# First raw-engine version of the two-layer cross-attention and LoRA feed-forward kernel, with hand-placed SBUF and hand-written semaphores

A Trainium2 kernel in raw Bass, reviewed for correctness before it was run.

## The reference

~~~python
import numpy as np
import jax
import jax.numpy as jnp
def _softmax(x, axis=-1):
    return jax.nn.softmax(x, axis=axis)
def _gelu(x):
    return jax.nn.gelu(x, approximate=True)
def _silu(x):
    return jax.nn.silu(x)
def _sigmoid(x):
    return jax.nn.sigmoid(x)
def _layernorm(x, axis=-1, eps=1e-05):
    m = jnp.mean(x, axis=axis, keepdims=True)
    v = jnp.var(x, axis=axis, keepdims=True)
    return (x - m) / jnp.sqrt(v + eps)
def _scatter_add(tgt, idx, src, axis=0):
    return tgt.at[idx].add(src)
def _segment_sum(src, seg, n):
    return jax.ops.segment_sum(src, seg, n)
kernel_name = 'mk_xattn_ffn_d2_seqx_r4_e4c340'
def setup_inputs(seed: int=0):
    np.random.seed(seed)
    _w = jnp.asarray
    def _rec_inputs():
        import jax
        import jax.numpy as jnp
        _rk = jax.random.key(seed)
        x = -0.000125 + 0.9999 * jax.random.normal(jax.random.fold_in(_rk, 1), (2, 512, 1024), jnp.float32)
        _lenS = 512 - jax.random.randint(jax.random.fold_in(_rk, 7), (2,), 0, max(1, 512 // 4) + 1, jnp.int32)
        _lenS2 = 1024 - jax.random.randint(jax.random.fold_in(_rk, 8), (2,), 0, max(1, 1024 // 4) + 1, jnp.int32)
        _ctx_4096P = jax.random.normal(jax.random.fold_in(_rk, 11), (2, 16, 1024), jnp.float32)
        _ctx_4096c = jax.random.dirichlet(jax.random.fold_in(_rk, 511), 0.3 * jnp.ones((16,), jnp.float32), (2, 1024))
        _ctx_4096t = jnp.einsum('bsk,bkd->bsd', _ctx_4096c, _ctx_4096P)
        _ctx_4096t = _ctx_4096t * jax.lax.rsqrt(jnp.mean(jnp.square(_ctx_4096t)) + 1e-12) * 0.953939
        ctx_4096 = -5.72187e-05 + 0.999849 * (_ctx_4096t + 0.3 * jax.random.normal(jax.random.fold_in(_rk, 611), (2, 1024, 1024), jnp.float32))
        return (x, ctx_4096)
    x, ctx_4096 = _rec_inputs()
    def _L0_xattn_setup():
        import jax, jax.numpy as jnp
        import numpy as np
        QMIN = 0.0
        QMAX = 255.0
        def fake_quant(x, scale, zp):
            s = scale.reshape(())
            z = zp.reshape(())
            q = jnp.clip(jnp.round(x / s + z), QMIN, QMAX)
            return (q - z) * s
        key = jax.random.key(seed)
        k1, k2 = jax.random.split(key)
        B, M, K, N = (4, 512, 1024, 1024)
        x1 = jax.random.normal(k1, (B, M, K), dtype=jnp.float32)
        x2 = jax.random.normal(k2, (B, K, N), dtype=jnp.float32)
        x1_scale = jnp.full((1,), 8.0 / 255.0, dtype=jnp.float32)
        x1_zp = jnp.full((1,), 128.0, dtype=jnp.float32)
        x2_scale = jnp.full((1,), 8.0 / 255.0, dtype=jnp.float32)
        x2_zp = jnp.full((1,), 128.0, dtype=jnp.float32)
        return {'x1': x1, 'x2': x2, 'x1_scale': x1_scale, 'x1_zp': x1_zp, 'x2_scale': x2_scale, 'x2_zp': x2_zp}
    _L0_xattn_all = _L0_xattn_setup()
    _L0_xattn_in = {k: v for k, v in _L0_xattn_all.items() if k in ('x1_scale', 'x1_zp', 'x2_scale', 'x2_zp')}
    del _L0_xattn_all
    def _L0_ffn_setup():
        import jax, jax.numpy as jnp
        import numpy as np
        B, S, D_IN, D_OUT = (2, 512, 1024, 1024)
        E, K, R = (8, 2, 16)
        SCALING = 32.0 / 16.0
        key = jax.random.key(seed)
        ks = jax.random.split(key, 6)
        x = jax.random.normal(ks[0], (B, S, D_IN), dtype=jnp.float32)
        gate_w = jax.random.normal(ks[1], (E, D_IN), dtype=jnp.float32) * 0.02
        base_w = jax.random.normal(ks[2], (D_OUT, D_IN), dtype=jnp.float32) * 0.02
        base_b = jax.random.normal(ks[3], (D_OUT,), dtype=jnp.float32) * 0.02
        lora_A = jax.random.normal(ks[4], (E, R, D_IN), dtype=jnp.float32) * 0.02
        lora_B = jax.random.normal(ks[5], (E, D_OUT, R), dtype=jnp.float32) * 0.02
        return {'x': x, 'gate_w': gate_w, 'base_w': base_w, 'base_b': base_b, 'lora_A': lora_A, 'lora_B': lora_B}
    _L0_ffn_all = _L0_ffn_setup()
    _L0_ffn_in = {k: v for k, v in _L0_ffn_all.items() if k in ('gate_w', 'base_w', 'base_b', 'lora_A', 'lora_B')}
    del _L0_ffn_all
    def _L1_xattn_setup():
        import jax, jax.numpy as jnp
        import numpy as np
        key = jax.random.key(seed)
        k1, k2 = jax.random.split(key)
        B, Lq, Lk, D = (16, 256, 512, 1024)
        query = jax.random.normal(k1, (B, Lq, D), dtype=jnp.float32)
        key_t = jax.random.normal(k2, (B, Lk, D), dtype=jnp.float32)
        return {'query': query, 'key': key_t}
    _L1_xattn_all = _L1_xattn_setup()
    _L1_xattn_in = {k: v for k, v in _L1_xattn_all.items() if k in ()}
    del _L1_xattn_all
    def _L1_ffn_setup():
        import jax, jax.numpy as jnp
        import numpy as np
        B_, S, D_IN, D_OUT = (4, 512, 1024, 1024)
        N, RANK, ALPHA = (8, 16, 32)
        SCALE = ALPHA / RANK
        key = jax.random.key(seed)
        kx, ka, kb, kw, kbias = jax.random.split(key, 5)
        x = jax.random.normal(kx, (B_, S, D_IN), dtype=jnp.float32)
        lora_A = jax.random.normal(ka, (N, RANK, D_IN), dtype=jnp.float32) * (1.0 / np.sqrt(D_IN))
        lora_B = jax.random.normal(kb, (N, D_OUT, RANK), dtype=jnp.float32) * (1.0 / np.sqrt(RANK))
        W = jax.random.normal(kw, (D_OUT, D_IN), dtype=jnp.float32) * (1.0 / np.sqrt(D_IN))
        bias = jax.random.normal(kbias, (D_OUT,), dtype=jnp.float32) * 0.01
        lora_weights = jnp.full((N,), 1.0 / N, dtype=jnp.float32)
        return {'x': x, 'lora_A': lora_A, 'lora_B': lora_B, 'W': W, 'bias': bias, 'lora_weights': lora_weights}
    _L1_ffn_all = _L1_ffn_setup()
    _L1_ffn_in = {k: v for k, v in _L1_ffn_all.items() if k in ('lora_A', 'lora_B', 'W', 'bias', 'lora_weights')}
    del _L1_ffn_all
    return {'x': x, 'ctx_4096': ctx_4096, 'L0_xattn_x1_scale': _L0_xattn_in['x1_scale'], 'L0_xattn_x1_zp': _L0_xattn_in['x1_zp'], 'L0_xattn_x2_scale': _L0_xattn_in['x2_scale'], 'L0_xattn_x2_zp': _L0_xattn_in['x2_zp'], 'L0_ffn_gate_w': _L0_ffn_in['gate_w'], 'L0_ffn_base_w': _L0_ffn_in['base_w'], 'L0_ffn_base_b': _L0_ffn_in['base_b'], 'L0_ffn_lora_A': _L0_ffn_in['lora_A'], 'L0_ffn_lora_B': _L0_ffn_in['lora_B'], 'L1_ffn_lora_A': _L1_ffn_in['lora_A'], 'L1_ffn_lora_B': _L1_ffn_in['lora_B'], 'L1_ffn_W': _L1_ffn_in['W'], 'L1_ffn_bias': _L1_ffn_in['bias'], 'L1_ffn_lora_weights': _L1_ffn_in['lora_weights']}
def reference(x, ctx_4096, L0_xattn_x1_scale, L0_xattn_x1_zp, L0_xattn_x2_scale, L0_xattn_x2_zp, L0_ffn_gate_w, L0_ffn_base_w, L0_ffn_base_b, L0_ffn_lora_A, L0_ffn_lora_B, L1_ffn_lora_A, L1_ffn_lora_B, L1_ffn_W, L1_ffn_bias, L1_ffn_lora_weights):
    import jax
    import jax.numpy as jnp
    def _L0_xattn_ref(x1, x2, x1_scale, x1_zp, x2_scale, x2_zp):
        import jax, jax.numpy as jnp
        import numpy as np
        QMIN = 0.0
        QMAX = 255.0
        def fake_quant(x, scale, zp):
            s = scale.reshape(())
            z = zp.reshape(())
            q = jnp.clip(jnp.round(x / s + z), QMIN, QMAX)
            return (q - z) * s
        q1 = fake_quant(x1, x1_scale, x1_zp)
        q2 = fake_quant(x2, x2_scale, x2_zp)
        return jnp.matmul(q1, q2)
    def _L0_ffn_ref(x, gate_w, base_w, base_b, lora_A, lora_B):
        import jax, jax.numpy as jnp
        import numpy as np
        B, S, D_IN, D_OUT = (2, 512, 1024, 1024)
        E, K, R = (8, 2, 16)
        SCALING = 32.0 / 16.0
        gate_logits = jnp.einsum('bsd,ed->bse', x, gate_w)
        weights, selected = jax.lax.top_k(gate_logits, K)
        weights = jax.nn.softmax(weights.astype(jnp.float32), axis=2).astype(x.dtype)
        result = jnp.einsum('bsd,od->bso', x, base_w) + base_b
        w_full = jnp.sum(jax.nn.one_hot(selected, E, dtype=x.dtype) * weights[..., None], axis=2)
        low = jnp.einsum('bsd,erd->ebsr', x, lora_A)
        lora_out = jnp.einsum('ebsr,eor,bse->bso', low, lora_B, w_full)
        result = result + SCALING * lora_out
        return result
    def _L1_xattn_ref(query, key):
        import jax, jax.numpy as jnp
        import numpy as np
        a = jnp.einsum('bqd,bkd->bqk', query, key)
        e = jax.nn.softmax(a, axis=-1)
        c = jnp.einsum('bqk,bkd->bqd', e, key)
        return c
    def _L1_ffn_ref(x, lora_A, lora_B, W, bias, lora_weights):
        import jax, jax.numpy as jnp
        import numpy as np
        B_, S, D_IN, D_OUT = (4, 512, 1024, 1024)
        N, RANK, ALPHA = (8, 16, 32)
        SCALE = ALPHA / RANK
        h = jnp.einsum('bsd,nrd->nbsr', x, lora_A)
        coef = (SCALE * lora_weights)[:, None, None]
        lora_out = jnp.einsum('nbsr,nor->bso', h, lora_B * coef)
        base = jnp.einsum('bsd,od->bso', x, W) + bias
        return base + lora_out
    x = x + _L0_xattn_ref(_layernorm(x, axis=-1), ctx_4096, L0_xattn_x1_scale, L0_xattn_x1_zp, L0_xattn_x2_scale, L0_xattn_x2_zp)
    x = x + _L0_ffn_ref(_layernorm(x, axis=-1), L0_ffn_gate_w, L0_ffn_base_w, L0_ffn_base_b, L0_ffn_lora_A, L0_ffn_lora_B)
    x = x + _L1_xattn_ref(_layernorm(x, axis=-1), ctx_4096)
    x = x + _L1_ffn_ref(_layernorm(x, axis=-1), L1_ffn_lora_A, L1_ffn_lora_B, L1_ffn_W, L1_ffn_bias, L1_ffn_lora_weights)
    return x
_drawn_inputs = setup_inputs
def setup_inputs(seed=0):
    import zlib
    import numpy as np
    out = dict(_drawn_inputs(seed))
    spreads = {'L1_ffn_lora_weights': (0.125, 0.6)}
    factors = {'L0_ffn_gate_w': 8.0,
     'L0_ffn_base_b': 64.0,
     'L0_ffn_lora_A': 8.0,
     'L0_ffn_lora_B': 8.0,
     'L1_ffn_bias': 64.0}
    for name, (base, spread) in spreads.items():
        noise = np.random.default_rng([zlib.crc32(name.encode()), seed]).standard_normal(out[name].shape)
        drawn = base * np.exp(spread * noise) if base else spread * noise
        out[name] = jnp.asarray(drawn.astype(out[name].dtype))
    for name, factor in factors.items():
        out[name] = (out[name] * factor).astype(out[name].dtype)
    return out
~~~

## The kernel

A first version; none has passed the check yet.

The kernel runs forty jobs (two batches, five matmul stages, four row tiles) as one software pipeline over all five engines. While PE multiplies job n, VectorE and ScalarE normalise, quantise, transpose-evacuate and split the rows of job n+1, and the next weight matrices stream through a three-slot `raw` ring. The quantised product uses exact bf16 integers with row and column corrections, and the other products use three float32r passes over high and low halves. SBUF is packed by hand with overlays, and every cross-engine dependency is a counted semaphore.

~~~python
from concourse import mybir
from contextlib import ExitStack
F32 = mybir.dt.float32
F32R = mybir.dt.float32r
BF16 = mybir.dt.bfloat16
U32 = mybir.dt.uint32
ALU = mybir.AluOpType
ACT = mybir.ActivationFunctionType
AX = mybir.AxisListType
def two_layer_kernel(nc, x, ctx, ctx_t, q_scalars, gate_t, w0_t, b0, a0_t, bb0_t, a1_t, bb1_t, w1_t, b1, lora_w, out):
    P = nc.NUM_PARTITIONS
    BATCHES, ROWS, D = x.shape
    KT = D // P
    TILES = ROWS // P
    HALF = D // 2
    KH = KT // 2
    EXPERTS, RANK = 8, 16
    ER = EXPERTS * RANK
    TOP = 2
    SCALING = 2.0
    EPS = 1e-5
    QMAX = 255.0
    MID = 128.0
    MAGIC = 12582912.0
    QMM, FFN0, QK, PV, FFN1 = STAGES = range(5)
    JOBS = len(STAGES) * TILES
    RAW = 3
    def job(b, s, t):
        return JOBS * b + TILES * s + t
    def stage_of(n):
        b, r = divmod(n, JOBS)
        return b, r // TILES, r % TILES
    def row_no(n):
        b, s, t = stage_of(n)
        return (JOBS - TILES) * b + TILES * (s - 1) + t
    def tile_no(n):
        b, _, t = stage_of(n)
        return TILES * b + t
    def lora_no(n):
        b, s, t = stage_of(n)
        return 2 * TILES * b + TILES * (s == FFN1) + t
    def norm_no(n):
        b, s, t = stage_of(n)
        return (JOBS - TILES) * b + TILES * (s if s < PV else s - 1) + t
    def add_no(n):
        b, s, t = stage_of(n)
        return 3 * TILES * b + TILES * {QMM: 0, FFN0: 1, FFN1: 2}[s] + t
    N = JOBS * BATCHES
    has_lora = lambda s: s in (FFN0, FFN1)
    PER_WINDOW = {QMM: (("lora0a",), ("lora0b",), (), ()),
                  FFN0: (3, 3, 2, 0), QK: (3, 3, 2, 0), PV: (3, 3, 2, 0), FFN1: (4, 4, 4, 4)}
    MATRIX = {FFN0: ["kt"] * KT, QK: ["v"] * KT, PV: ["w1"] * KT, FFN1: ["q2"] * KT + ["w0"] * KT}
    units = []
    for b in range(BATCHES):
        for s in STAGES:
            todo = [(m, i % KT) for i, m in enumerate(MATRIX.get(s, []))]
            if s == FFN1 and b == BATCHES - 1:
                todo = []
            for t in range(TILES):
                n = job(b, s, t)
                if s == QMM:
                    units += [(n, m, b, 0) for m in PER_WINDOW[s][t]]
                    continue
                take, todo = todo[:PER_WINDOW[s][t]], todo[PER_WINDOW[s][t]:]
                units += [(n, m, b + (s == FFN1), k) for m, k in take]
                if s == QK and t == TILES - 1:
                    units += [(n, "lora1a", b, 0), (n, "lora1b", b, 0)]
    unit_no = {(m, b, k): u for u, (_, m, b, k) in enumerate(units)}
    window_units = {n: [u for u, w in enumerate(units) if w[0] == n] for n in range(-1, N)}
    es = ExitStack()
    with es:
        at = [(nc.sbuf_base + 31) // 32 * 32]
        size = {F32: 4, F32R: 4, BF16: 2, U32: 4}
        def place(name, shape, dt, over=None):
            if over is None:
                over = at[0]
                n = size[dt]
                for d in shape[1:]:
                    n *= d
                at[0] += (n + 31) // 32 * 32
            return es.enter_context(nc.sbuf_tensor_at(name, shape, dt, offset=over)) if False else \
                nc.alloc_sbuf_tensor_at(name, shape, dt, offset=over), over
        x_sb, _ = place("x_sb", [P, TILES, D], F32)
        r0_hi, _ = place("r0_hi", [P, KT, D], F32R)
        r0_lo, _ = place("r0_lo", [P, KT, D], F32R)
        r1_hi, r1_hi_at = place("r1_hi", [P, KT, D], F32R)
        r1_lo, r1_lo_at = place("r1_lo", [P, KT, D], F32R)
        first_ctx, _ = place("first_ctx", [P, KT, D], F32, over=r1_hi_at)
        first_w0, _ = place("first_w0", [P, KT, D], F32, over=r1_lo_at)
        rt_hi, _ = place("rt_hi", [P, 2, KT, P], F32R)
        rt_lo, rt_lo_at = place("rt_lo", [P, 2, KT, P], F32R)
        q1_t = [place(f"q1_t{i}", [P, KT, P], BF16, over=rt_lo_at + i * KT * P * 4)[0] for i in range(2)]
        e_sb, e_at = place("e_sb", [P, TILES, D], F32)
        q2, _ = place("q2", [P, KT, D], BF16, over=e_at)
        rows, _ = place("rows", [P, 2, D], F32)
        q1, q1_at = place("q1", [P, 2, D], BF16)
        over_q1 = q1_at + D * 2
        lowt_hi, _ = place("lowt_hi", [P, P], F32R, over=over_q1)
        lowt_lo, _ = place("lowt_lo", [P, P], F32R, over=over_q1 + 512)
        low_s, _ = place("low_s", [P, ER], F32, over=over_q1 + 1024)
        raw, _ = place("raw", [P, RAW, D], F32)
        a_hi, _ = place("a_hi", [P, KT, ER + EXPERTS], F32R)
        a_lo, _ = place("a_lo", [P, KT, ER + EXPERTS], F32R)
        bb_hi, _ = place("bb_hi", [P, D], F32R)
        bb_lo, _ = place("bb_lo", [P, D], F32R)
        vec, _ = place("vec", [P, D], F32)
        ident, _ = place("ident", [P, P], F32)
        ident16, _ = place("ident16", [P, P], BF16)
        ones16, _ = place("ones16", [P, P], BF16)
        gate_raw, _ = place("gate_raw", [P, KT, EXPERTS], F32)
        low, _ = place("low", [P, ER + EXPERTS], F32)
        small, _ = place("small", [P, 112], F32)
        idx, _ = place("idx", [P, 8], U32)
        free = [0]
        def cols(n=1):
            free[0] += n
            assert free[0] <= 112
            return small[:, free[0] - n:free[0]]
        s1, z1, s2, z2 = scal = cols(), cols(), cols(), cols()
        inv_s1, inv_s2, s12 = cols(), cols(), cols()
        row_f, col_f, col_add, d2 = cols(), cols(), cols(), cols()
        stats, mv = cols(12), cols(2 * TILES)
        var_eps, rstd = cols(TILES), cols(TILES)
        minus_half, coef, coef_raw = cols(), cols(), cols()
        q1_sum, row_term = cols(TILES), cols(TILES)
        neg_max, e_sum, e_inv = cols(2), cols(TILES), cols(TILES)
        top, gap, gap_exp, gap_den, top_w, idx_f = cols(8), cols(), cols(), cols(), cols(TOP), cols(TOP)
        expert_no, one_hot, expert_w = cols(EXPERTS), cols(TOP * EXPERTS), cols(EXPERTS)
        acc = es.enter_context(nc.psum_tensor("acc", [P, 2, D], F32))
        tp = es.enter_context(nc.psum_tensor("tp", [P, 2, HALF], F32))
        low_ps = es.enter_context(nc.psum_tensor("low_ps", [P, HALF], F32))
        lowt_ps = es.enter_context(nc.psum_tensor("lowt_ps", [P, HALF], F32))
        sem = lambda name: es.enter_context(nc.semaphore(name))
        scalars_in = sem("scalars_in")
        x_in = [sem(f"x_in{t}") for t in range(TILES)]
        first_ctx_in = [sem(f"first_ctx_in{k}") for k in range(KT)]
        first_w0_in = [sem(f"first_w0_in{k}") for k in range(KT)]
        raw_in = [sem(f"raw_in{i}") for i in range(RAW)]
        gate_in = sem("gate_in")
        bias_in = sem("bias_in")
        out_done = [sem(f"out_done{t}") for t in range(TILES)]
        consts_ready = sem("consts_ready")
        pool_step = sem("pool_step")
        rstd_ready = sem("rstd_ready")
        x_added = sem("x_added")
        dve_step = sem("dve_step")
        scalars_ready = sem("scalars_ready")
        var_ready = sem("var_ready")
        rows_ready = sem("rows_ready")
        q1_rounded = sem("q1_rounded")
        row_term_ready = sem("row_term_ready")
        lo_done = sem("lo_done")
        first_lo = sem("first_lo")
        unit_lo = sem("unit_lo")
        gate_lo = sem("gate_lo")
        acc_free = sem("acc_free")
        col_term_ready = sem("col_term_ready")
        max_ready = sem("max_ready")
        gap_ready = sem("gap_ready")
        low_ready = sem("low_ready")
        lowt_lo_done = sem("lowt_lo_done")
        act_step = sem("act_step")
        first_hi = sem("first_hi")
        unit_hi = sem("unit_hi")
        gate_hi = sem("gate_hi")
        q1_ready = sem("q1_ready")
        x_row_added = sem("x_row_added")
        hi_done = sem("hi_done")
        exp_done = sem("exp_done")
        gap_exp_ready = sem("gap_exp_ready")
        lowt_hi_done = sem("lowt_hi_done")
        tr_done = sem("tr_done")
        acc_done = sem("acc_done")
        low_done = sem("low_done")
        lowt_done = sem("lowt_done")
        colsum_done = sem("colsum_done")
        dest = {"kt": (r1_hi, r1_lo), "v": (r0_hi, r0_lo), "w1": (r1_hi, r1_lo), "w0": (r0_hi, r0_lo)}
        def unit_dest(m, k):
            if m in dest:
                return dest[m][0][:, k, :], dest[m][1][:, k, :]
            if m in ("lora0a", "lora1a"):
                return a_hi[:, :, 0:ER], a_lo[:, :, 0:ER]
            return bb_hi[:, :], bb_lo[:, :]
        def unit_raw(u):
            m, slot = units[u][1], raw[:, u % RAW, :]
            if m in ("lora0a", "lora1a"):
                return slot.rearrange("p (k e) -> p k e", k=KT)
            return slot
        def unit_source(m, b, k):
            r = slice(k * P, (k + 1) * P)
            return {"kt": ctx_t[b, r, :], "v": ctx[b, r, :], "q2": ctx[b, r, :], "w1": w1_t[r, :], "w0": w0_t[r, :],
                    "lora0a": a0_t, "lora0b": bb0_t, "lora1a": a1_t, "lora1b": bb1_t}[m]
        def last_reader(m, b):
            if m in ("lora0a", "lora0b", "kt"):
                return job(b - 1, FFN1, TILES - 1) if b else None
            if m in ("v", "lora1a", "lora1b"):
                return job(b, FFN0, TILES - 1)
            if m == "w1":
                return job(b, QK, TILES - 1)
            return job(b - 1, PV, TILES - 1)
        block = es.enter_context(nc.Block())
        @block.sync
        def _(sp):
            for dst, src in zip(scal, q_scalars):
                sp.dma_start(dst, src.partition_broadcast(P)).then_inc(scalars_in, 16)
            sp.dma_start(coef_raw, lora_w).then_inc(scalars_in, 16)
            sp.dma_start(x_sb[:, 0, :], x[0, 0:P, :]).then_inc(x_in[0], 16)
            for k in range(KT):
                sp.dma_start(first_ctx[:, k, :], ctx[0, k * P:(k + 1) * P, :]).then_inc(first_ctx_in[k], 16)
            for t in range(1, TILES):
                sp.dma_start(x_sb[:, t, :], x[0, t * P:(t + 1) * P, :]).then_inc(x_in[t], 16)
            sp.dma_start(gate_raw[:, :, :], gate_t).then_inc(gate_in, 16)
            for k in range(KT):
                sp.dma_start(first_w0[:, k, :], w0_t[k * P:(k + 1) * P, :]).then_inc(first_w0_in[k], 16)
            for u, (_, m, b, k) in enumerate(units):
                if u >= RAW:
                    sp.wait_ge(unit_lo, u - RAW + 1)
                sp.dma_start(raw[:, u % RAW, :], unit_source(m, b, k)).then_inc(raw_in[u % RAW], 16)
        @block.gpsimd
        def _(pool):
            steps = [0]
            def own(ins):
                steps[0] += 1
                ins.then_inc(pool_step, 1)
                pool.wait_ge(pool_step, steps[0])
            own(nc.gpsimd.memset(ident[:, :], 0.0))
            own(nc.gpsimd.affine_select(out=ident[:, :], in_=ident[:, :], compare_op=ALU.not_equal, fill=1.0,
                                        base=0, pattern=[[-1, P]], channel_multiplier=1))
            nc.gpsimd.tensor_copy(ident16[:, :], ident[:, :])
            nc.gpsimd.memset(ones16[:, :], 1.0)
            nc.gpsimd.memset(minus_half, -0.5)
            for e in range(EXPERTS):
                last = nc.gpsimd.memset(expert_no[:, e:e + 1], float(e))
            own(last)
            nc.gpsimd.memset(top_w, 0.0).then_inc(consts_ready, 1)
            def inverse_deviation(n):
                t = stage_of(n)[2]
                pool.wait_ge(var_ready, norm_no(n) + 1)
                nc.gpsimd.tensor_tensor(out=rstd[:, t:t + 1], in0=var_eps[:, t:t + 1], in1=minus_half,
                                        op=ALU.pow).then_inc(rstd_ready, 1)
            def add_vector(n):
                b, s, t = stage_of(n)
                if s == QMM:
                    pool.wait_ge(x_row_added, tile_no(n) + 1)
                    pool.wait_ge(col_term_ready, b + 1)
                else:
                    pool.wait_ge(rows_ready, row_no(n) + 1)
                    pool.wait_ge(bias_in, 16 * (2 * b + (1 if s == FFN0 else 2)))
                nc.gpsimd.tensor_tensor(out=x_sb[:, t, :], in0=x_sb[:, t, :], in1=vec[:, :],
                                        op=ALU.add).then_inc(x_added, 1)
            inverse_deviation(0)
            for n in range(-1, N):
                b, s, t = stage_of(n)
                if n >= 1 and stage_of(n - 1)[1] in (QMM, FFN0, PV):
                    inverse_deviation(n - 1 + TILES)
                nxt = n + 1
                if nxt < N and stage_of(nxt)[1] in (QMM, FFN0, FFN1):
                    add_vector(nxt)
                if n + 2 < N and n + 2 >= 1 and stage_of(n + 2)[1] == QMM:
                    inverse_deviation(n + 2)
        @block.vector
        def _(dve):
            steps = [0]
            def own(ins):
                steps[0] += 1
                ins.then_inc(dve_step, 1)
                dve.wait_ge(dve_step, steps[0])
            def norm_stats(n):
                t = stage_of(n)[2]
                st = stats.rearrange("p (h c) -> p h c", h=2)
                nc.vector.bn_stats(out=st[:, 0, :], in_=x_sb[:, t, 0:HALF])
                own(nc.vector.bn_stats(out=st[:, 1, :], in_=x_sb[:, t, HALF:D]))
                own(nc.vector.bn_aggr(out=mv[:, 2 * t:2 * t + 2], in_=st))
                nc.vector.tensor_scalar(var_eps[:, t:t + 1], mv[:, 2 * t + 1:2 * t + 2], EPS, None,
                                        ALU.add).then_inc(var_ready, 1)
                dve.wait_ge(var_ready, norm_no(n) + 1)
            def round_q(dst, v):
                own(nc.vector.tensor_scalar(v, v, MAGIC, MAGIC, ALU.add, ALU.max))
                return nc.vector.tensor_scalar(dst, v, MAGIC + QMAX, MAGIC + MID, ALU.min, ALU.subtract)
            def make_rows(n):
                b, s, t = stage_of(n)
                dst = rows[:, n % 2, :]
                if n >= 2:
                    if stage_of(n - 2)[1] == QMM:
                        dve.wait_ge(q1_ready, tile_no(n - 2) + 1)
                    else:
                        dve.wait_ge(tr_done, 2 * (n - 2) + 2)
                if s == PV:
                    nc.vector.tensor_scalar(dst, e_sb[:, t, :], e_inv[:, t:t + 1], None,
                                            ALU.mult).then_inc(rows_ready, 1)
                    return
                dve.wait_ge(rstd_ready, norm_no(n) + 1)
                normed = nc.vector.tensor_scalar(dst, x_sb[:, t, :], mv[:, 2 * t:2 * t + 1], rstd[:, t:t + 1],
                                                 ALU.subtract, ALU.mult)
                if s != QMM:
                    normed.then_inc(rows_ready, 1)
                    return
                own(normed)
                own(nc.vector.tensor_scalar(dst, dst, inv_s1, z1, ALU.mult, ALU.add))
                own(nc.vector.tensor_scalar(dst, dst, MAGIC, MAGIC, ALU.add, ALU.max))
                nc.vector.tensor_scalar(dst, dst, MAGIC + QMAX, None, ALU.min).then_inc(q1_rounded, 1)
            def finish_q1(n):
                t = stage_of(n)[2]
                dve.wait_ge(q1_ready, tile_no(n) + 1)
                nc.vector.tensor_scalar(row_term[:, t:t + 1], q1_sum[:, t:t + 1], row_f, None,
                                        ALU.mult).then_inc(row_term_ready, 1)
            def split_low_half(n):
                for h in range(2):
                    ks = slice(h * KH, (h + 1) * KH)
                    dve.wait_ge(hi_done, 2 * n + h + 1)
                    nc.vector.tensor_tensor(out=rt_lo[:, n % 2, ks, :],
                                            in0=tp[:, h, :].rearrange("p (k r) -> p k r", k=KH),
                                            in1=rt_hi[:, n % 2, ks, :].bitcast(F32),
                                            op=ALU.subtract).then_inc(lo_done, 1)
            def do_unit(u):
                _, m, b, k = units[u]
                src = unit_raw(u)
                dve.wait_ge(unit_hi, u + 1)
                if m == "q2":
                    round_q(q2[:, k, :], src).then_inc(unit_lo, 1)
                    return
                hi, lo = unit_dest(m, k)
                if m == "lora1b":
                    nc.vector.scalar_tensor_tensor(out=lo, in0=src, scalar=coef, in1=hi.bitcast(F32),
                                                   op0=ALU.mult, op1=ALU.subtract).then_inc(unit_lo, 1)
                else:
                    nc.vector.tensor_tensor(out=lo, in0=src, in1=hi.bitcast(F32), op=ALU.subtract).then_inc(unit_lo, 1)
                if m == "lora0a":
                    dve.wait_ge(gate_hi, b + 1)
                    nc.vector.tensor_tensor(out=a_lo[:, :, ER:], in0=gate_raw[:, :, :],
                                            in1=a_hi[:, :, ER:].bitcast(F32), op=ALU.subtract).then_inc(gate_lo, 1)
            def column_term(b):
                if b:
                    dve.wait_ge(x_added, add_no(job(b - 1, FFN1, TILES - 1)) + 1)
                dve.wait_ge(colsum_done, b + 1)
                nc.vector.tensor_scalar(vec[:, 0:HALF], low_ps[:, :], col_add, col_f, ALU.add, ALU.mult)
                nc.vector.tensor_scalar(vec[:, HALF:D], lowt_ps[:, :], col_add, col_f, ALU.add,
                                        ALU.mult).then_inc(col_term_ready, 1)
            def take_sums(n):
                b, s, t = stage_of(n)
                dve.wait_ge(acc_done, n + 1)
                a, xt = acc[:, n % 2, :], x_sb[:, t, :]
                if s == QK:
                    own(nc.vector.tensor_reduce(out=neg_max[:, 0:1], in_=a, axis=AX.X, op=ALU.max))
                    if tile_no(n):
                        dve.wait_ge(exp_done, tile_no(n))
                    nc.vector.tensor_scalar(neg_max[:, 1:2], neg_max[:, 0:1], -1.0, None,
                                            ALU.mult).then_inc(max_ready, 1)
                    return
                if s in (QMM, FFN0, FFN1):
                    dve.wait_ge(x_added, add_no(n) + 1)
                if s == QMM:
                    added = nc.vector.scalar_tensor_tensor(out=xt, in0=a, scalar=s12, in1=xt, op0=ALU.mult, op1=ALU.add)
                else:
                    added = nc.vector.tensor_tensor(out=xt, in0=a, in1=xt, op=ALU.add)
                added.then_inc(acc_free, 1)
                dve.wait_ge(acc_free, n + 1)
                if s != FFN1:
                    if s != QK:
                        norm_stats(n + TILES)
            def invert_sum(n):
                t = stage_of(n)[2]
                dve.wait_ge(exp_done, tile_no(n) + 1)
                nc.vector.reciprocal(e_inv[:, t:t + 1], e_sum[:, t:t + 1]).then_inc(acc_free, 1)
                dve.wait_ge(acc_free, n + 1)
            def low_rank(n):
                b, s, t = stage_of(n)
                dve.wait_ge(low_done, lora_no(n) + 1)
                if n and lora_no(n):
                    dve.wait_ge(lowt_done, lora_no(n))
                if s == FFN1:
                    nc.vector.tensor_copy(low_s[:, :], low_ps[:, 0:ER]).then_inc(low_ready, 1)
                    return
                own(nc.vector.tensor_copy(low[:, :], low_ps[:, 0:ER + EXPERTS]))
                logits = low[:, ER:]
                own(nc.vector.max(out=top, in_=logits))
                nc.vector.max_index(out=idx[:, :], in_max=top, in_values=logits)
                nc.vector.tensor_tensor(out=gap, in0=top[:, 1:2], in1=top[:, 0:1], op=ALU.subtract).then_inc(gap_ready, 1)
                dve.wait_ge(gap_ready, TILES * b + t + 1)
                own(nc.vector.tensor_copy(idx_f, idx[:, 0:TOP]))
                dve.wait_ge(gap_exp_ready, TILES * b + t + 1)
                own(nc.vector.tensor_scalar(gap_den, gap_exp, 1.0, None, ALU.add))
                own(nc.vector.reciprocal(top_w[:, 0:1], gap_den))
                own(nc.vector.tensor_tensor(out=top_w[:, 1:2], in0=gap_exp, in1=top_w[:, 0:1], op=ALU.mult))
                for i in range(TOP):
                    oh = nc.vector.tensor_scalar(one_hot[:, i * EXPERTS:(i + 1) * EXPERTS], expert_no,
                                                 idx_f[:, i:i + 1], top_w[:, i:i + 1], ALU.is_equal, ALU.mult)
                own(oh)
                own(nc.vector.tensor_tensor(out=expert_w, in0=one_hot[:, 0:EXPERTS], in1=one_hot[:, EXPERTS:], op=ALU.add))
                nc.vector.scalar_tensor_tensor(
                    out=low_s[:, :].rearrange("p (e r) -> p e r", e=EXPERTS),
                    in0=low[:, 0:ER].rearrange("p (e r) -> p e r", e=EXPERTS), scalar=SCALING,
                    in1=expert_w.unsqueeze(2).to_broadcast([P, EXPERTS, RANK]),
                    op0=ALU.mult, op1=ALU.mult).then_inc(low_ready, 1)
            def split_low_rank(n):
                dve.wait_ge(lowt_hi_done, lora_no(n) + 1)
                nc.vector.tensor_tensor(out=lowt_lo[:, :], in0=lowt_ps[:, 0:P], in1=lowt_hi[:, :].bitcast(F32),
                                        op=ALU.subtract).then_inc(lowt_lo_done, 1)
            dve.wait_ge(scalars_in, 16 * 5)
            nc.vector.reciprocal(inv_s1, s1)
            nc.vector.reciprocal(inv_s2, s2)
            nc.vector.tensor_scalar(coef, coef_raw, SCALING, None, ALU.mult)
            nc.vector.tensor_scalar(d2, z2, -1.0, MID, ALU.mult, ALU.add)
            nc.vector.tensor_scalar(col_f, z1, -1.0, MID, ALU.mult, ALU.add)
            own(nc.vector.tensor_tensor(out=s12, in0=s1, in1=s2, op=ALU.mult))
            nc.vector.tensor_tensor(out=row_f, in0=s12, in1=d2, op=ALU.mult)
            nc.vector.tensor_tensor(out=col_f, in0=s12, in1=col_f, op=ALU.mult)
            nc.vector.tensor_scalar(col_add, d2, float(D), None, ALU.mult).then_inc(scalars_ready, 1)
            dve.wait_ge(scalars_ready, 1)
            dve.wait_ge(x_in[0], 16)
            norm_stats(0)
            dve.wait_ge(consts_ready, 1)
            make_rows(0)
            for k in range(KT):
                dve.wait_ge(first_hi, k + 1)
                round_q(q2[:, k, :], first_ctx[:, k, :]).then_inc(first_lo, 1)
            finish_q1(0)
            dve.wait_ge(x_in[1], 16)
            norm_stats(1)
            column_term(0)
            for k in range(KT):
                if k == 2:
                    make_rows(1)
                if k == 4:
                    finish_q1(1)
                dve.wait_ge(first_hi, KT + k + 1)
                nc.vector.tensor_tensor(out=r0_lo[:, k, :], in0=first_w0[:, k, :], in1=r0_hi[:, k, :].bitcast(F32),
                                        op=ALU.subtract).then_inc(first_lo, 1)
            for n in range(N):
                b, s, t = stage_of(n)
                nxt = n + 1
                todo = list(window_units[n])
                if n:
                    take_sums(n - 1)
                if nxt < N and nxt > 1:
                    make_rows(nxt)
                if todo:
                    do_unit(todo.pop(0))
                if has_lora(s):
                    low_rank(n)
                if nxt < N and stage_of(nxt)[1] == QMM and nxt > 1:
                    finish_q1(nxt)
                if n and stage_of(n - 1)[1] == QK:
                    invert_sum(n - 1)
                if len(todo) > 1:
                    do_unit(todo.pop(0))
                if nxt < N and stage_of(nxt)[1] != QMM:
                    split_low_half(nxt)
                if has_lora(s):
                    split_low_rank(n)
                for u in todo:
                    do_unit(u)
                if nxt == JOBS * (b + 1) and nxt < N:
                    column_term(b + 1)
                after = n + 2
                if after < N and stage_of(after)[1] == QMM:
                    ab, _, atile = stage_of(after)
                    dve.wait_ge(x_in[atile], 16 * (ab + 1))
                    norm_stats(after)
            take_sums(N - 1)
        @block.scalar
        def _(act):
            steps = [0]
            def finish_q1(n):
                t = stage_of(n)[2]
                act.wait_ge(q1_rounded, tile_no(n) + 1)
                if n > 1:
                    act.wait_ge(acc_done, n - 1)
                nc.scalar.activation(q1[:, n % 2, :], rows[:, n % 2, :], ACT.Copy, bias=-(MAGIC + MID),
                                     accum_out=q1_sum[:, t:t + 1]).then_inc(q1_ready, 1)
                act.wait_ge(row_term_ready, tile_no(n) + 1)
                nc.scalar.activation(x_sb[:, t, :], x_sb[:, t, :], ACT.Identity,
                                     bias=row_term[:, t:t + 1]).then_inc(x_row_added, 1)
            def split_high_half(n):
                s = stage_of(n)[1]
                for h in range(2):
                    ks = slice(h * KH, (h + 1) * KH)
                    act.wait_ge(tr_done, 2 * n + h + 1)
                    if s == QMM:
                        src = tp[:, h, 0:HALF // 2].bitcast(BF16).rearrange("p (k r) -> p k r", k=KH)
                        dst = q1_t[n % 2][:, ks, :]
                    else:
                        src = tp[:, h, :].rearrange("p (k r) -> p k r", k=KH)
                        dst = rt_hi[:, n % 2, ks, :]
                    nc.scalar.activation(dst, src, ACT.Copy).then_inc(hi_done, 1)
            def do_unit(u):
                _, m, b, k = units[u]
                src = unit_raw(u)
                act.wait_ge(raw_in[u % RAW], 16 * (u // RAW + 1))
                reader = last_reader(m, b)
                if reader is not None:
                    act.wait_ge(acc_done, reader + 1)
                if m == "kt" and b == 0:
                    act.wait_ge(first_lo, 2 * KT)
                if m == "q2":
                    nc.scalar.activation(src, src, ACT.Identity, bias=z2, scale=inv_s2).then_inc(unit_hi, 1)
                    return
                hi, _ = unit_dest(m, k)
                scale = coef if m == "lora1b" else 1.0
                nc.scalar.activation(hi, src, ACT.Copy, scale=scale).then_inc(unit_hi, 1)
                if m == "lora0a":
                    act.wait_ge(gate_in, 16)
                    nc.scalar.activation(a_hi[:, :, ER:], gate_raw[:, :, :], ACT.Copy).then_inc(gate_hi, 1)
            def exponentials(n):
                t = stage_of(n)[2]
                act.wait_ge(max_ready, tile_no(n) + 1)
                nc.scalar.activation(e_sb[:, t, :], acc[:, n % 2, :], ACT.Exp, bias=neg_max[:, 1:2],
                                     accum_out=e_sum[:, t:t + 1]).then_inc(exp_done, 1)
            def load_bias(b, s):
                act.wait_ge(x_added, add_no(job(b, QMM if s == FFN0 else FFN0, TILES - 1)) + 1)
                act.dma_start(vec[:, :], (b0 if s == FFN0 else b1).partition_broadcast(P)).then_inc(bias_in, 16)
            act.wait_ge(scalars_ready, 1)
            for k in range(KT):
                if k == 2:
                    act.wait_ge(q1_rounded, 1)
                    nc.scalar.activation(q1[:, 0, :], rows[:, 0, :], ACT.Copy, bias=-(MAGIC + MID),
                                         accum_out=q1_sum[:, 0:1]).then_inc(q1_ready, 1)
                if k == 4:
                    split_high_half(0)
                act.wait_ge(first_ctx_in[k], 16)
                nc.scalar.activation(first_ctx[:, k, :], first_ctx[:, k, :], ACT.Identity, bias=z2,
                                     scale=inv_s2).then_inc(first_hi, 1)
            act.wait_ge(row_term_ready, 1)
            nc.scalar.activation(x_sb[:, 0, :], x_sb[:, 0, :], ACT.Identity,
                                 bias=row_term[:, 0:1]).then_inc(x_row_added, 1)
            for k in range(KT):
                if k == 3:
                    finish_q1(1)
                act.wait_ge(first_w0_in[k], 16)
                nc.scalar.activation(r0_hi[:, k, :], first_w0[:, k, :], ACT.Copy).then_inc(first_hi, 1)
            for n in range(N):
                b, s, t = stage_of(n)
                nxt = n + 1
                todo = list(window_units[n])
                if n and stage_of(n - 1)[1] == QK:
                    exponentials(n - 1)
                if nxt < N and stage_of(nxt)[1] == QMM and nxt > 1:
                    finish_q1(nxt)
                if n and stage_of(n - 1)[1] == FFN1:
                    ob, _, ot = stage_of(n - 1)
                    act.wait_ge(acc_free, n)
                    act.dma_start(out[ob, ot * P:(ot + 1) * P, :], x_sb[:, ot, :]).then_inc(out_done[ot], 16)
                if todo:
                    do_unit(todo.pop(0))
                if s == FFN0:
                    act.wait_ge(gap_ready, tile_no(n) + 1)
                    nc.scalar.activation(gap_exp, gap, ACT.Exp).then_inc(gap_exp_ready, 1)
                if len(todo) > 1:
                    do_unit(todo.pop(0))
                if nxt < N:
                    split_high_half(nxt)
                if n >= 2 and stage_of(n - 2)[1] == FFN1 and stage_of(n - 2)[0] + 1 < BATCHES:
                    ob, _, ot = stage_of(n - 2)
                    act.wait_ge(out_done[ot], 16 * (ob + 1))
                    act.dma_start(x_sb[:, ot, :], x[ob + 1, ot * P:(ot + 1) * P, :]).then_inc(x_in[ot], 16)
                if s == QMM and t == TILES - 1:
                    load_bias(b, FFN0)
                if s == QK and t == 0:
                    load_bias(b, FFN1)
                if has_lora(s):
                    act.wait_ge(lowt_done, lora_no(n) + 1)
                    if n and lora_no(n):
                        act.wait_ge(acc_done, n)
                    nc.scalar.activation(lowt_hi[:, :], lowt_ps[:, 0:P], ACT.Copy).then_inc(lowt_hi_done, 1)
                for u in todo:
                    do_unit(u)
            act.wait_ge(acc_free, N)
            act.dma_start(out[BATCHES - 1, ROWS - P:ROWS, :], x_sb[:, TILES - 1, :]).then_inc(out_done[TILES - 1], 16)
            for t in range(TILES):
                act.wait_ge(out_done[t], 16 * BATCHES)
        @block.tensor
        def _(pe):
            def transposes(n):
                s = stage_of(n)[1]
                if s == QMM:
                    pe.wait_ge(q1_ready, tile_no(n) + 1)
                else:
                    pe.wait_ge(rows_ready, row_no(n) + 1)
                for h in range(2):
                    for i in range(KH):
                        k = h * KH + i
                        if s == QMM:
                            dst = tp[:, h, 0:HALF // 2].bitcast(BF16)[:, i * P:(i + 1) * P]
                            last = nc.tensor.transpose(dst, q1[:, n % 2, k * P:(k + 1) * P], ident16[:, :])
                        else:
                            last = nc.tensor.transpose(tp[:, h, i * P:(i + 1) * P],
                                                       rows[:, n % 2, k * P:(k + 1) * P], ident[:, :])
                    last.then_inc(tr_done, 1)
            def matrix_ready(s, b, k):
                if s == FFN0 and b == 0:
                    pe.wait_ge(first_lo, KT + k + 1)
                elif s == QMM and b == 0:
                    pe.wait_ge(first_lo, k + 1)
                else:
                    m = {QMM: "q2", FFN0: "w0", QK: "kt", PV: "v", FFN1: "w1"}[s]
                    pe.wait_ge(unit_lo, unit_no[m, b, k] + 1)
            def rows_split(n, h):
                if stage_of(n)[1] == QMM:
                    pe.wait_ge(hi_done, 2 * n + h + 1)
                else:
                    pe.wait_ge(lo_done, 2 * row_no(n) + h + 1)
            def column_sums(b):
                for h, dst in enumerate((low_ps, lowt_ps)):
                    for k in range(KT):
                        if h == 0:
                            matrix_ready(QMM, b, k)
                        last = nc.tensor.matmul(dst[:, :], ones16[:, :], q2[:, k, h * HALF:(h + 1) * HALF],
                                                start=(k == 0), stop=(k == KT - 1))
                last.then_inc(colsum_done, 1)
            PASSES = ((0, 0), (0, 1), (1, 0))
            pe.wait_ge(consts_ready, 1)
            transposes(0)
            column_sums(0)
            for n in range(N):
                b, s, t = stage_of(n)
                p = n % 2
                left = (rt_hi, rt_lo)
                right = {FFN0: (r0_hi, r0_lo), QK: (r1_hi, r1_lo), PV: (r0_hi, r0_lo), FFN1: (r1_hi, r1_lo)}.get(s)
                lora_left, lora_right = (a_hi, a_lo), (bb_hi, bb_lo)
                rows_split(n, 0)
                if n >= 2:
                    pe.wait_ge(acc_free, n - 1)
                if has_lora(s):
                    rows_split(n, 1)
                    if t == 0:
                        m = "lora0" if s == FFN0 else "lora1"
                        pe.wait_ge(unit_lo, unit_no[m + "a", b, 0] + 1)
                        pe.wait_ge(unit_lo, unit_no[m + "b", b, 0] + 1)
                        pe.wait_ge(gate_lo, b + 1)
                    if t == 0 and s == FFN0:
                        pe.wait_ge(col_term_ready, b + 1)
                    width = ER + EXPERTS if s == FFN0 else ER
                    if lora_no(n):
                        pe.wait_ge(low_ready, lora_no(n))
                    for k in range(KT):
                        for i, (l, r) in enumerate(PASSES):
                            last = nc.tensor.matmul(low_ps[:, 0:width], left[l][:, p, k, :], lora_left[r][:, k, 0:width],
                                                    start=(k == 0 and i == 0), stop=(k == KT - 1 and i == 2))
                    last.then_inc(low_done, 1)
                for k in range(KT):
                    if k == KH:
                        rows_split(n, 1)
                        if n + 1 < N:
                            transposes(n + 1)
                    if t == 0:
                        matrix_ready(s, b, k)
                    end = k == KT - 1 and not has_lora(s)
                    if s == QMM:
                        for h in range(2):
                            last = nc.tensor.matmul(acc[:, p, h * HALF:(h + 1) * HALF], q1_t[p][:, k, :],
                                                    q2[:, k, h * HALF:(h + 1) * HALF], start=(k == 0), stop=end)
                        continue
                    for i, (l, r) in enumerate(PASSES):
                        for h in range(2):
                            last = nc.tensor.matmul(acc[:, p, h * HALF:(h + 1) * HALF], left[l][:, p, k, :],
                                                    right[r][:, k, h * HALF:(h + 1) * HALF],
                                                    start=(k == 0 and i == 0), stop=(end and i == 2))
                    if has_lora(s) and k == KT - 2:
                        pe.wait_ge(low_ready, lora_no(n) + 1)
                        nc.tensor.transpose(lowt_ps[:, 0:P], low_s[:, :], ident[:, :]).then_inc(lowt_done, 1)
                if has_lora(s):
                    pe.wait_ge(lowt_lo_done, lora_no(n) + 1)
                    lt = (lowt_hi, lowt_lo)
                    for i, (l, r) in enumerate(PASSES):
                        for h in range(2):
                            last = nc.tensor.matmul(acc[:, p, h * HALF:(h + 1) * HALF], lt[l][:, :],
                                                    lora_right[r][:, h * HALF:(h + 1) * HALF], start=False, stop=(i == 2))
                last.then_inc(acc_done, 1)
                if n + 1 < N and stage_of(n + 1)[1] == QMM and stage_of(n + 1)[2] == 0:
                    column_sums(b + 1)
def kernel(x, ctx_4096, L0_xattn_x1_scale, L0_xattn_x1_zp, L0_xattn_x2_scale, L0_xattn_x2_zp, L0_ffn_gate_w,
           L0_ffn_base_w, L0_ffn_base_b, L0_ffn_lora_A, L0_ffn_lora_B, L1_ffn_lora_A, L1_ffn_lora_B, L1_ffn_W,
           L1_ffn_bias, L1_ffn_lora_weights):
    import numpy as np
    import concourse.bacc as bacc
    from concourse.bass_utils import run_bass_kernel_spmd
    P = 128
    c = np.ascontiguousarray
    def k_tiles(m):
        m = np.asarray(m)
        return c(m.reshape(-1, P, m.shape[1]).transpose(1, 0, 2).reshape(P, -1))
    lora_a_t = lambda a: k_tiles(np.asarray(a).reshape(-1, a.shape[2]).T)
    lora_b_t = lambda a: c(np.asarray(a).transpose(0, 2, 1).reshape(-1, a.shape[1]))
    rank = L1_ffn_lora_A.shape[1]
    arrays = {
        "x": c(x), "ctx": c(ctx_4096), "ctx_t": c(np.asarray(ctx_4096).transpose(0, 2, 1)),
        "s1": c(L0_xattn_x1_scale), "z1": c(L0_xattn_x1_zp), "s2": c(L0_xattn_x2_scale), "z2": c(L0_xattn_x2_zp),
        "gate_t": k_tiles(np.asarray(L0_ffn_gate_w).T), "w0_t": c(np.asarray(L0_ffn_base_w).T), "b0": c(L0_ffn_base_b),
        "a0_t": lora_a_t(L0_ffn_lora_A), "bb0_t": lora_b_t(L0_ffn_lora_B),
        "a1_t": lora_a_t(L1_ffn_lora_A), "bb1_t": lora_b_t(L1_ffn_lora_B),
        "w1_t": c(np.asarray(L1_ffn_W).T), "b1": c(L1_ffn_bias),
        "lora_w": c(np.repeat(np.asarray(L1_ffn_lora_weights), rank).reshape(-1, 1)),
    }
    nc = bacc.Bacc("TRN2", target_bir_lowering=False, num_devices=1, dynamic_dma_scratch_size=1024)
    dram = {n: nc.dram_tensor(n, a.shape, mybir.dt.from_np(a.dtype), kind="ExternalInput").ap() for n, a in arrays.items()}
    out = nc.dram_tensor("out", arrays["x"].shape, mybir.dt.float32, kind="ExternalOutput").ap()
    g = dram["gate_t"].rearrange("p (k e) -> p k e", e=L0_ffn_gate_w.shape[0])
    two_layer_kernel(nc, dram["x"], dram["ctx"], dram["ctx_t"], [dram[n] for n in ("s1", "z1", "s2", "z2")], g,
                     dram["w0_t"], dram["b0"], dram["a0_t"], dram["bb0_t"], dram["a1_t"], dram["bb1_t"], dram["w1_t"],
                     dram["b1"], dram["lora_w"], out)
    got = run_bass_kernel_spmd(nc, [arrays], core_ids=[0])
    return got.results[0]["out"]
~~~

## The check

The check is the build for the chip, then a run in the instruction-level simulator with its race detector on. The run must end, and the outputs must be finite and agree with the reference within bounds. The ways it can end:

A. it passes
B. a data race: two accesses to the same memory (SBUF, PSUM or DRAM) that nothing orders, a PSUM bank conflict among them
C. a semaphore race: a wait that different increments can meet, or an increment or clear that is not ordered with a wait and can change what the wait sees
D. deadlock or hang: instructions wait on each other for ever, whether the build finds the cycle, the simulator stops, or the run times out
E. NaN or inf turns up in an output or on the way
F. wrong values: finite, but they differ from the reference by more than the check allows
G. a read of memory that was never written or still holds another tile's data, or an access out of bounds
H. the build refuses the kernel: no space, an operand or instruction that the hardware rules do not allow, or a check of the builder such as low-precision accumulation
I. the chip stops the program with an error

## The review, before the run

**Space and banks.** The placed SBUF tensors sum to 228,096 bytes per partition. 224 KiB is 229,376, and less the 1,024-byte scratch it is 228,352. That leaves 256 bytes for whatever already sits below `nc.sbuf_base`, which is tight but plausible. PSUM is `acc` 4 banks, `tp` 2, `low_ps` 1 and `lowt_ps` 1, exactly eight. `small` uses 107 of 112 columns.

**Start-up data paths found safe.**
- `scalars_in` gets five increments of 16 and is waited at `16 * 5`.
- `ident`, `ones16`, `minus_half` and `expert_no` are covered by `own(last)` and then `consts_ready`.
- `q2` chunks: ACT increments `first_hi`, DVE waits `k + 1`, and PE waits `first_lo`.
- `tp` halves are separate banks. `transposes(1)` follows `rows_split(0, 1)`, so ACT has already read both halves.
- `x_sb[:, 0, :]` passes DVE to ACT to Pool through `row_term_ready` and `x_row_added`.
- `raw` slots are reloaded only after `unit_lo` reaches `u - RAW + 1`.
- `low_ps` and `lowt_ps` are read by `column_term` before FFN0 reuses them, through `col_term_ready`.

**Accumulation and numerics found safe.** Each `acc` bank holds one group, with `start` only on its first matmul. The magic-number rounding, the 128 offset and the `row_f`, `col_f`, `col_add` algebra match the reference.

**Least trusted: the second start-up loop, over the `first_w0` chunks, ACT against DVE.**

ACT runs `if k == 3: finish_q1(1)` before it makes chunk 3. At that point `first_hi` is 8 (context chunks) + 3 (w0 chunks 0, 1, 2) = 11. Inside `finish_q1(1)` ACT writes `q1` and then blocks on `act.wait_ge(row_term_ready, tile_no(n) + 1)`, which is `row_term_ready >= 2`.

DVE supplies that second increment in its own `finish_q1(1)`, under `if k == 4`. To reach k = 4 it must first finish k = 3, whose wait is `dve.wait_ge(first_hi, KT + k + 1)`, which is 12.

- ACT holds the twelfth `first_hi` behind `row_term_ready >= 2`.
- DVE holds the second `row_term_ready` behind `first_hi >= 12`.

Nothing else increments either semaphore, so the cycle does not depend on timing. Everything before it does complete. `make_rows(1)` at k = 2 gets `rstd_ready` 2, because Pool finishes `add_vector(0)` after `column_term(0)`. `q1_rounded` therefore reaches 2 and ACT really does enter the second wait. PE then starves at k = 3 of `matrix_ready(FFN0, 0, k)` at the latest.

**A second stall behind the first.** `norm_stats` waits on its own count, `dve.wait_ge(var_ready, norm_no(n) + 1)`. DVE calls it for jobs 0, 1 and 2. At n = 1, `take_sums(0)` calls `norm_stats(4)`, while `norm_stats(3)` comes only at the end of that trip. The fourth increment is then waited as `norm_no(4) + 1 = 5`, so DVE waits for itself. Pool calls `inverse_deviation(4)` before `inverse_deviation(3)` in the same order, so its count labels are wrong too. Batch 1 repeats this pattern at n = 21.

The Trainium skill's "Debugging Trainium Hangs" lists an unsatisfiable set of semaphore waits first among the causes of kernel-level hangs. Both places are that.

**What could come earlier.** The build might refuse something: `ALU.pow` in a GpSimd `tensor_tensor`, `ACT.Copy` with the pointer scale `coef`, or the 256-byte SBUF margin. No code line closes these, though each looks deliberate. No unordered pair of accesses was found before the stall. Same-engine read-after-write there goes through `own` or an explicit self-wait. No unwritten byte is read up to that point.

Chances: A 1%, B 3%, C 2%, D 83%, E 1%, F 1%, G 1%, H 7%, I 1%.

Forecast: D.

## The result

The version deadlocked.

~~~text
DeadlockException: Deadlock detected!
simulate(): machine quiescent with 43 timeline(s) still parked — deadlock:
  core 0 I-113: parked on SemWait { wait: SyncWait { sync_type: semaphore, id: 142, ant_name: Some("unit_lo"), wait_mode: sem_ge_imm, wait_value: Some(1), wait_reg: None }, receive_overhead_ns: 0 }
  core 0 I-1641: parked on SemWait { wait: SyncWait { sync_type: semaphore, id: 139, ant_name: Some("row_term_ready"), wait_mode: sem_ge_imm, wait_value: Some(2), wait_reg: None }, receive_overhead_ns: 8 }
  core 0 I-1643: parked on DeviceAcquire { device: Engine { engine: Activation, component: WAIT_STAGE }, role: OTHER, parts: DeviceParts { mask: 65535, mode: 0 } }
  core 0 I-1645: parked on DeviceAcquire { device: Engine { engine: Activation, component: WAIT_STAGE }, role: OTHER, parts: DeviceParts { mask: 65535, mode: 0 } }
  core 0 I-1647: parked on DeviceAcquire { device: Engine { engine: Activation, component: WAIT_STAGE }, role: OTHER, parts: DeviceParts { mask: 65535, mode: 0 } }
  core 0 I-1649: parked on DeviceAcquire { device: Engine { engine: Activation, component: WAIT_STAGE }, role: OTHER, parts: DeviceParts { mask: 65535, mode: 0 } }
  core 0 I-1651: parked on DeviceAcquire { device: Engine { engine: Activation, component: WAIT_STAGE }, role: OTHER, parts: DeviceParts { mask: 65535, mode: 0 } }
  core 0 I-1653: parked on DeviceAcquire { device: Engine { engine: Activation, component: WAIT_STAGE }, role: OTHER, parts: DeviceParts { mask: 65535, mode: 0 } }
  core 0 I-1655: parked on DeviceAcquire { device: Engine { engine: Activation, component: WAIT_STAGE }, role: OTHER, parts: DeviceParts { mask: 65535, mode: 0 } }
  core 0 I-1657: parked on DeviceAcquire { device: Engine { engine: Activation, component: WAIT_STAGE }, role: OTHER, parts: DeviceParts { mask: 65535, mode: 0 } }
  core 0 I-2243: parked on DeviceAcquire { device: Engine { engine: PE, component: WAIT_STAGE }, role: OTHER, parts: DeviceParts { mask: 65535, mode: 0 } }
  core 0 I-2243: parked on SemWait { wait: SyncWait { sync_type: semaphore, id: 156, ant_name: Some("hi_done"), wait_mode: sem_ge_imm, wait_value: Some(3), wait_reg: None }, receive_overhead_ns: 29 }
  core 0 I-2244: parked on DeviceAcquire { device: Engine { engine: PE, component: WAIT_STAGE }, role: OTHER, parts: DeviceParts { mask: 65535, mode: 0 } }
  core 0 I-2245: parked on DeviceAcquire { device: Engine { engine: PE, component: WAIT_STAGE }, role: OTHER, parts: DeviceParts { mask: 65535, mode: 0 } }
[cut]
~~~

## The repair

A later version passed the same check. Against the failing version:

~~~diff
--- before.py
+++ after.py
@@ -41,7 +41,7 @@
         return 2 * TILES * b + TILES * (s == FFN1) + t
     def norm_no(n):
         b, s, t = stage_of(n)
-        return (JOBS - TILES) * b + TILES * (s if s < PV else s - 1) + t
+        return TILES * b + t if s == QMM else 3 * TILES * b + TILES * {FFN0: 0, QK: 1, FFN1: 2}[s] + t
     def add_no(n):
         b, s, t = stage_of(n)
         return 3 * TILES * b + TILES * {QMM: 0, FFN0: 1, FFN1: 2}[s] + t
@@ -78,8 +78,7 @@
                 for d in shape[1:]:
                     n *= d
                 at[0] += (n + 31) // 32 * 32
-            return es.enter_context(nc.sbuf_tensor_at(name, shape, dt, offset=over)) if False else \
-                nc.alloc_sbuf_tensor_at(name, shape, dt, offset=over), over
+            return nc.alloc_sbuf_tensor_at(name, shape, dt, offset=over), over
         x_sb, _ = place("x_sb", [P, TILES, D], F32)
         r0_hi, _ = place("r0_hi", [P, KT, D], F32R)
         r0_lo, _ = place("r0_lo", [P, KT, D], F32R)
@@ -141,10 +140,12 @@
         out_done = [sem(f"out_done{t}") for t in range(TILES)]
         consts_ready = sem("consts_ready")
         pool_step = sem("pool_step")
+        input_rstd_ready = sem("input_rstd_ready")
         rstd_ready = sem("rstd_ready")
         x_added = sem("x_added")
         dve_step = sem("dve_step")
         scalars_ready = sem("scalars_ready")
+        input_var_ready = sem("input_var_ready")
         var_ready = sem("var_ready")
         rows_ready = sem("rows_ready")
         q1_rounded = sem("q1_rounded")
@@ -234,10 +235,10 @@
             own(last)
             nc.gpsimd.memset(top_w, 0.0).then_inc(consts_ready, 1)
             def inverse_deviation(n):
-                t = stage_of(n)[2]
-                pool.wait_ge(var_ready, norm_no(n) + 1)
+                _, s, t = stage_of(n)
+                pool.wait_ge(input_var_ready if s == QMM else var_ready, norm_no(n) + 1)
                 nc.gpsimd.tensor_tensor(out=rstd[:, t:t + 1], in0=var_eps[:, t:t + 1], in1=minus_half,
-                                        op=ALU.pow).then_inc(rstd_ready, 1)
+                                        op=ALU.pow).then_inc(input_rstd_ready if s == QMM else rstd_ready, 1)
             def add_vector(n):
                 b, s, t = stage_of(n)
                 if s == QMM:
@@ -266,14 +267,15 @@
                 ins.then_inc(dve_step, 1)
                 dve.wait_ge(dve_step, steps[0])
             def norm_stats(n):
-                t = stage_of(n)[2]
+                _, s, t = stage_of(n)
+                ready = input_var_ready if s == QMM else var_ready
                 st = stats.rearrange("p (h c) -> p h c", h=2)
                 nc.vector.bn_stats(out=st[:, 0, :], in_=x_sb[:, t, 0:HALF])
                 own(nc.vector.bn_stats(out=st[:, 1, :], in_=x_sb[:, t, HALF:D]))
                 own(nc.vector.bn_aggr(out=mv[:, 2 * t:2 * t + 2], in_=st))
                 nc.vector.tensor_scalar(var_eps[:, t:t + 1], mv[:, 2 * t + 1:2 * t + 2], EPS, None,
-                                        ALU.add).then_inc(var_ready, 1)
-                dve.wait_ge(var_ready, norm_no(n) + 1)
+                                        ALU.add).then_inc(ready, 1)
+                dve.wait_ge(ready, norm_no(n) + 1)
             def round_q(dst, v):
                 own(nc.vector.tensor_scalar(v, v, MAGIC, MAGIC, ALU.add, ALU.max))
                 return nc.vector.tensor_scalar(dst, v, MAGIC + QMAX, MAGIC + MID, ALU.min, ALU.subtract)
@@ -289,7 +291,7 @@
                     nc.vector.tensor_scalar(dst, e_sb[:, t, :], e_inv[:, t:t + 1], None,
                                             ALU.mult).then_inc(rows_ready, 1)
                     return
-                dve.wait_ge(rstd_ready, norm_no(n) + 1)
+                dve.wait_ge(input_rstd_ready if s == QMM else rstd_ready, norm_no(n) + 1)
                 normed = nc.vector.tensor_scalar(dst, x_sb[:, t, :], mv[:, 2 * t:2 * t + 1], rstd[:, t:t + 1],
                                                  ALU.subtract, ALU.mult)
                 if s != QMM:
@@ -468,6 +470,8 @@
                     act.wait_ge(acc_done, n - 1)
                 nc.scalar.activation(q1[:, n % 2, :], rows[:, n % 2, :], ACT.Copy, bias=-(MAGIC + MID),
                                      accum_out=q1_sum[:, t:t + 1]).then_inc(q1_ready, 1)
+            def add_row_term(n):
+                t = stage_of(n)[2]
                 act.wait_ge(row_term_ready, tile_no(n) + 1)
                 nc.scalar.activation(x_sb[:, t, :], x_sb[:, t, :], ACT.Identity,
                                      bias=row_term[:, t:t + 1]).then_inc(x_row_added, 1)
@@ -520,12 +524,12 @@
                 act.wait_ge(first_ctx_in[k], 16)
                 nc.scalar.activation(first_ctx[:, k, :], first_ctx[:, k, :], ACT.Identity, bias=z2,
                                      scale=inv_s2).then_inc(first_hi, 1)
-            act.wait_ge(row_term_ready, 1)
-            nc.scalar.activation(x_sb[:, 0, :], x_sb[:, 0, :], ACT.Identity,
-                                 bias=row_term[:, 0:1]).then_inc(x_row_added, 1)
+            add_row_term(0)
             for k in range(KT):
                 if k == 3:
                     finish_q1(1)
+                if k == 6:
+                    add_row_term(1)
                 act.wait_ge(first_w0_in[k], 16)
                 nc.scalar.activation(r0_hi[:, k, :], first_w0[:, k, :], ACT.Copy).then_inc(first_hi, 1)
             for n in range(N):
@@ -549,6 +553,8 @@
                     do_unit(todo.pop(0))
                 if nxt < N:
                     split_high_half(nxt)
+                if nxt < N and stage_of(nxt)[1] == QMM and nxt > 1:
+                    add_row_term(nxt)
                 if n >= 2 and stage_of(n - 2)[1] == FFN1 and stage_of(n - 2)[0] + 1 < BATCHES:
                     ob, _, ot = stage_of(n - 2)
                     act.wait_ge(out_done[ot], 16 * (ob + 1))
~~~

## Which parts matter

Each of these was run through the same check:

- only the part of the repair at lines 44 to 82 (from `return (JOBS - TILES) * b + TILES * (s if s < PV else s - 1) + t`) of the failing version: deadlocked, as before
- only the part of the repair at lines 144 to 148 (from `rstd_ready = sem("rstd_ready")`) of the failing version: deadlocked, as before
- only the part of the repair at lines 471 to 525 (from `act.wait_ge(row_term_ready, tile_no(n) + 1)`) of the failing version: deadlocked, as before
- the repair without its part at lines 44 to 82 (from `return (JOBS - TILES) * b + TILES * (s if s < PV else s - 1) + t`) of the failing version: deadlocked, as before
- the repair without its part at lines 275 to 292 (from `ALU.add).then_inc(var_ready, 1)`) of the failing version: deadlocked, as before
- the repair without its part at lines 529 to 552 (from `act.wait_ge(first_w0_in[k], 16)`) of the failing version: deadlocked, as before

## Why

**The cycle that stopped the run.** It sits in the start-up loops over the `first_w0` chunks, between ScalarE (ACT) and VectorE (DVE).

ACT, in code order:
- The context loop gives `first_hi` 8.
- Chunks 0, 1 and 2 raise it to 11.
- At `if k == 3: finish_q1(1)` it writes `q1`, raises `q1_ready` to 2, and reaches `act.wait_ge(row_term_ready, tile_no(n) + 1)`, which is 2.
- Chunk 3, the twelfth `first_hi`, comes after that wait.

DVE, in code order:
- `finish_q1(0)` gives `row_term_ready` 1.
- At k = 2, `make_rows(1)` gives `q1_rounded` 2.
- At k = 3, `dve.wait_ge(first_hi, KT + k + 1)` needs 12.
- Its own `finish_q1(1)`, the second `row_term_ready`, comes at k = 4.

So ACT waits for an increment that DVE places after its wait for chunk 3, and ACT places chunk 3 after its own wait.

The message fits:
- I-1641 is parked on `row_term_ready` with value 2, and other instructions are parked on Activation's `WAIT_STAGE`.
- PE is parked on `hi_done` at 3. That is `rows_split(1, 0)`, 2 * 1 + 0 + 1, and `split_high_half(1)` lies in ACT's main loop.
- SP is parked on `unit_lo` at 1, which is u = 3, 3 - 3 + 1. Its first increment lies in DVE's main loop.

No DVE wait is among the lines shown; the list is cut.

**A second fault, by counting.** DVE calls `norm_stats` for jobs 0, 1 and 2. At n = 1, `take_sums(0)` then calls it for job 4, before job 3. That is the fourth `var_ready`, yet it waits for `norm_no(4) + 1`, which is 5. DVE would wait for itself.

**A third fault, by counting.** At n = 1 ACT runs `finish_q1(2)`, with its wait for `row_term_ready` 3, before `do_unit` for `lora0b`. DVE runs that `do_unit`, waiting for `unit_hi` 2, before its `finish_q1(2)`. This is the first cycle's shape again. At n = 19, 20 and 21 the order and the non-empty window are the same.

**What removes them.**
- First: `add_row_term` is split out of ACT's `finish_q1`. ACT now calls it at `if k == 6:`, so chunks 3 to 5 come first and DVE can pass k = 3.
- Third: `add_row_term(nxt)` is called after `split_high_half(nxt)`, behind the first units.
- Second: input norms get `input_var_ready` and `input_rstd_ready`, and `norm_no` numbers each family separately. Each counter then rises in the order of its labels.

These are cures. The dependencies remain, and only their order and counting change. The row term still follows `row_term_ready`, and Pool's addition still waits for `x_row_added`. Dropping the `if False else` expression in `place` changes nothing.

**What the runs settle.** The whole repair passes. None of the three parts run alone suffices, and each of the three left out is needed by the rest:
- Without the `norm_no` part, job 4 is the first increment of the new `var_ready` but waits for 5.
- Without lines 275 to 292, Pool waits on `input_var_ready`, which nothing raises.
- Without lines 529 to 552, nothing adds the row term after tile 0, so `x_row_added` stays at 1.

These are half-applied repairs, so they do not isolate the second or third fault in the original code. Those two rest on the counts above. Curing only the first cycle in full was not run.

## On a chip

Yes, the code would hang on a chip too, because each engine issues in its own order and neither missing increment has another source. The Trainium skill's "Debugging Trainium Hangs" names unsatisfiable semaphore waits as a cause of kernel hangs, ended by the execution timeout; no chip run is shown.

## The review in hindsight

The review was right in letter and place. The deciding step was counting `first_hi` to 11 at ACT's `if k == 3: finish_q1(1)` and setting its wait for `row_term_ready` 2 against DVE's wait for 12 ahead of `if k == 4`. It also showed that everything before the cycle completes, so ACT truly enters that wait. The `norm_stats` self-wait was counted correctly as well.

One real gap: it stopped at two stalls. The same `finish_q1` pair is called in the main loops, where ACT has it before the first `do_unit` and DVE has it after. At n = 1 the window holds `lora0b`, so that is a third cycle, and a fix of the two named places alone would have left it.

PE's stopping point was also given loosely. The review said `matrix_ready(FFN0, 0, k)` "at the latest", whereas the message shows `hi_done` at 3, which is the start of job 1.

## What to carry to other kernels

When two engines hand work back and forth in hand-written order, write both instruction lists side by side at every call site of a helper that waits, and check that each awaited increment comes before any wait that depends on the waiter's later work. A helper that both produces and then waits for a reply is best split, so the reply can be awaited later. When a wait value is computed from a job label, list the increments in program order: labels that arrive out of order on one counter can make a wait that its own engine cannot meet, and can let another wait pass on a different job's increment. After finding one such cycle, count on to the next, since here three lay in a row.
